# A change to a kernel

A Trainium2 kernel in raw Bass. Each change is traced through the code before it is run; then its result is given, and at the end why.

## The inputs

From the reference program:

~~~python
kernel_name = 'mk_gnn_resnorm_d4_gnn_r8_1d0580'
~~~

The reference program's inputs, by name, type and shape:

~~~text
x: float32 [6250, 64]
src: int32 [206250]
dst: int32 [206250]
edge_attr_16: float32 [206250, 16]
edge_attr_32: float32 [206250, 32]
L0_gnn_W1: float32 [160, 64]
L0_gnn_b1: float32 [64]
L0_gnn_W2: float32 [64, 64]
L0_gnn_b2: float32 [64]
L1_gnn_W_l: float32 [64, 64]
L1_gnn_b_l: float32 [64]
L1_gnn_W_r: float32 [64, 64]
L1_gnn_b_r: float32 [64]
L1_gnn_W_e: float32 [16, 64]
L1_gnn_att: float32 [4, 16]
L1_gnn_bias: float32 [64]
L1_gnn_gamma: float32 [64]
L1_gnn_beta: float32 [64]
L2_gnn_W: float32 [64, 64]
L2_gnn_a: float32 [128]
~~~

## The kernel

This version passes the check below. Parts that the changes do not touch are left out, as marked.

~~~python
import numpy as np
import concourse.bass as bass
from concourse import mybir
from contextlib import ExitStack
F32 = mybir.dt.float32
BF16 = mybir.dt.bfloat16
I32 = mybir.dt.int32
ALU = mybir.AluOpType
ACT = mybir.ActivationFunctionType
AX = mybir.AxisListType.X
P = 128
N = 6250
E = 206250
D = 64
HEADS = 4
B = 7
Q = 4
GQ = 8
FOUR = 4
U = 16
NB = -(-E // (P * B))
NT = NB * B
ETILES = -(-E // P)
RB = -(-NT // P)
NTP = RB * P
# ... lines 26 to 30 left out
HI = -(-(N + 1) // P)
# ... lines 32 to 42 left out
SP_TILES = 4
# ... lines 44 to 58 left out
ROW_W = 4 * P
PORTION = -(-SB // 5)
PORTIONS = [(0, PORTION), (PORTION, PORTION)] + [(2 * PORTION + k * (PORTION - 1), PORTION - 1) for k in range(3)]
# ... lines 62 to 67 stand in the diff
class Layer:
    def __init__(self, index, name, gathered, window, attr, heads, gather_table, window_table):
        self.index = index
        self.name, self.gathered, self.window, self.attr, self.heads = name, gathered, window, attr, heads
        self.gather_table, self.window_table = gather_table, window_table
        self.msg = D + heads
        self.row = D + 2 * heads
        self.parts = 3 if window == D else 1
        self.win_dt = BF16 if self.parts == 3 else F32
def in_slot(slot):
    return 16 * sum(min(B, ETILES - n * B) for n in range(slot, NB, GQ))
class Batch:
    def __init__(self, loop, c):
        self.loop, self.c = loop, c
        self.q = c % Q
        self.n = loop * U + c
        self.turn = loop * (U // Q) + c // Q
        self.gq = c % GQ
        self.gturn = loop * (U // GQ) + c // GQ
        self.four, self.fours = c // FOUR % 2, loop * (U // FOUR) + c // FOUR
        self.eights = loop * (U // (2 * FOUR)) + c // (2 * FOUR)
    def __add__(self, d):
        return Batch(self.loop, self.c + d)
    def exists(self):
        return not isinstance(self.n, int) or 0 <= self.n < NB
    def used(self, back=0):
        return self.n + 1 - back
    def landed(self, dmas=1):
        return (self.turn + 1) * (16 * dmas)
    def fours_landed(self):
        return (self.eights + 1) * 16
    def tiles(self):
        return min(B, ETILES - self.n * B) if isinstance(self.n, int) else B
    def rows_landed(self, index):
        return self.gturn * (16 * B) + 16 * self.tiles() + index * in_slot(self.gq)
    def landed_before(self, dmas=1):
        return self.turn * (16 * dmas)
def wait(eng, sem, count):
    if not isinstance(count, int) or count > 0:
        eng.wait_ge(sem, count)
def over_batches(first, step):
    for n in range(first, NB + 3):
# ... lines 110 to 121 stand in the diff
    return S["masks"][:, :, :, :].rearrange("p r a e -> p (r a e)")[0:M, NTP:2 * NTP]
# ... lines 123 to 131 left out
def edge_pass(nc, L, S, hist):
    soft = L.heads > 0
# ... lines 134 to 138 left out
    with ctx:
        def sb(name, shape, dt=F32):
            return ctx.enter_context(nc.sbuf_tensor(f"{L.name}_{name}", shape, dt))
        def pb(name, shape):
            return ctx.enter_context(nc.psum_tensor(f"{L.name}_{name}", shape, F32))
        def sem(name):
# ... lines 145 to 151 stand in the diff
        relv = rel[:].rearrange("p q (b e) -> p q b e", b=B)
        sums = [pb(f"sums{n}", [P, 512]) for n in range(2)]
# ... lines 154 to 156 left out
        rel_of, lane_of, lanes_of = (consts[:, o:o + w] for o, w in ((0, NT), (LANES, 1), (LANES, D // 2)))
# ... lines 158 to 164 stand in the diff
        if ax:
            attrT = sb("attrT", [P, 2, FOUR, len(groups), P])
        if soft:
# ... lines 168 to 171 left out
            msg = sb("msg", [P, Q, B, L.msg])
# ... lines 173 to 202 left out
        if per_batch:
            ring = 2 * per_batch
            hots = sb("hots", [P, max(ring * OCTET * (P + HI), PORTION * ROW_W if hist else 0)], BF16)
            hot_src = hots[:, 0:ring * OCTET * P].rearrange("p (q g e k) -> p q g e k", q=ring, g=OCTET // K2, k=K2)
            hot_key = hots[:, ring * OCTET * P:ring * OCTET * (P + HI)].rearrange(
                "p (q g e k) -> p q g e k", q=ring, g=OCTET // K2, k=K2)
# ... lines 209 to 214 stand in the diff
            step_rows = hots[:, 0:PORTION * ROW_W].rearrange("p (b w) -> p b w", w=ROW_W)
# ... lines 216 to 231 left out
        scan_at = turns_at + len(turns)
# ... lines 233 to 238 stand in the diff
        written = sem("written")
        sums_made = sem("sums_made")
        sums_copied = sem("sums_copied")
# ... lines 242 to 248 stand in the diff
            attr_in = [sem(f"attr_in{q}") for q in range(2)]
        if soft:
            edges_in = [sem(f"edges_in{q}") for q in range(Q)]
# ... lines 252 to 260 left out
# ... lines 261 to 267 stand in the diff
# ... lines 268 to 290 left out
        def step_groups(n):
            return [(h, k + g, g) for h, (k, m) in enumerate(PORTIONS) for g in range(m)
# ... lines 293 to 298 stand in the diff
        def _(sp):
            def load_rel(r):
                if r.exists() and r.c % 2 == 0:
                    wait(sp, masks_made, r.used(Q - 1))
# ... lines 303 to 321 stand in the diff
                    sp.dma_start(Tv[bass.ds(o.n, 1), :, :].rearrange("a p w -> p (a w)"),
# ... lines 323 to 382 left out
            def later_writes(n):
# ... lines 384 to 390 left out
                if n in fills:
                    k = KP * fills.index(n) // len(fills)
# ... lines 393 to 398 stand in the diff
# ... lines 399 to 402 left out
            sp.wait_ge(written, 16 * (4 + 2 * HEADS * hist))
        @block.gpsimd
# ... lines 405 to 416 stand in the diff
                pool.wait_ge(back_copied, max(g + 1 for g, some in enumerate(backs) if any(row == r for _, row in some)))
# ... lines 418 to 422 left out
        def _(dve):
            def one_hots(b):
# ... lines 425 to 432 left out
                else:
                    nc.vector.tensor_tensor(hot[:, b.q, :, :], relv[:, b.q, :, :],
# ... lines 435 to 442 stand in the diff
                wait(dve, gathered[b.gq], b.rows_landed(L.index))
                wait(dve, z_made, b.used())
                if H == 1:
                    wait(dve, logits_turned, b.used(1))
                if not soft:
                    wait(dve, sums_made, b.used(Q))
# ... lines 449 to 492 left out
            def count_nodes(n):
# ... lines 494 to 500 left out
                        nc.vector.tensor_scalar(node_lo[:, g % 2, e, :], S["iota"][:, :], step_lo[:, k + e:k + e + 1], None,
                                                ALU.is_equal)
                        last = nc.vector.tensor_scalar(node_hi[:, g % 2, e, :], S["iota"][:, 0:HI], step_hi[:, k + e:k + e + 1],
                                                       step_edges[:, k + e:k + e + 1], ALU.is_equal, ALU.mult)
# ... lines 505 to 511 left out
                if n == RANK_AT[3]:
# ... lines 513 to 519 stand in the diff
                if soft and d.exists():
# ... lines 521 to 540 left out
                if soft and (i + 2).exists():
# ... lines 542 to 548 stand in the diff
                    dve.wait_ge(tails_in, 16 * len(PASS_TAILS))
                    for c, (_, k) in enumerate(PASS_TAILS):
                        last = widen(v, L, wide[0:k, c, :, :], tails[0:k, c, :, :])
                    last.then_inc(wide_made, 1)
# ... lines 553 to 606 left out
                    v.tensor_scalar(minus_lanes[:, :], S["iota"][0:1, :], -1.0, None, ALU.mult).then_inc(step_found, 1)
# ... lines 608 to 633 left out
            dve.wait_ge(placed, 1)
# ... lines 635 to 640 stand in the diff
            def copy_sums(b):
                wait(act, sums_made, b.used())
# ... lines 643 to 655 left out
            def exponentiate(b):
                wait(act, diff_ready, b.used())
                wait(act, sums_made, b.used(Q))
                wait(act, stored[b.q], b.landed_before())
                act.activation(outv[:, b.q, :, L.msg:L.row],
                               max_in[(b.q + 1) % 2][:, 0:B * H].rearrange("p (b h) -> p b h", h=H), ACT.Copy)
# ... lines 662 to 667 stand in the diff
                h, e = at // HALF_OCTETS, at % HALF_OCTETS * OCTET
# ... lines 669 to 673 left out
                act.activation(halves[h % 2][:, :, e:e + OCTET], build_of[at % len(banks)].rearrange("p e h -> p h e"), ACT.Copy).then_inc(blocks_copied, 1)
# ... lines 675 to 699 left out
            def copy_cols(n):
                for h, q, g in step_groups(n):
                    act.wait_ge(groups_made, q + 1)
                    for to, a in ((S["src_lo"][:, q * P:(q + 1) * P], 0), (S["keys"][:, q * P:(q + 1) * P], 1),
                                  (rho[:, g, :], 2)):
                        if h and a == 2:
                            act.wait_ge(tiles_hot, h + 1)
# ... lines 707 to 715 stand in the diff
                if soft and d.exists():
# ... lines 717 to 722 stand in the diff
                    copy_octet(p, 0)
# ... lines 724 to 735 left out
        def _(pe):
# ... lines 737 to 743 stand in the diff
                w = L.window
                if ax:
                    wait(pe, attr_in[b.four], b.fours_landed())
                for t0, nt in groups or [(0, B)]:
# ... lines 748 to 750 left out
                                  S["attr_w"][ax][0:nt * ax, 0:nt * w], start=True, stop=True)
# ... lines 752 to 758 stand in the diff
                wait(pe, max_ready, b.used())
                if isinstance(b.n, int):
                    wait(pe, act_done, min(b.n + 2, NB))
                else:
                    wait(pe, act_done, b.used(-1))
# ... lines 764 to 770 left out
            def make_sums(b):
# ... lines 772 to 776 left out
                else:
                    wait(pe, gathered[b.gq], b.rows_landed(L.index))
                wait(pe, sums_copied, b.used(2))
                for j in range(B):
                    if soft:
                        rhs = msg[:, b.q, j, :]
                    elif L.window:
# ... lines 784 to 790 stand in the diff
                for h, (k, m) in enumerate(PORTIONS):
# ... lines 792 to 902 left out
class Chain:
    def __init__(self, eng, sem):
        self.eng, self.sem, self.count = eng, sem, 0
    def __call__(self, instruction):
        instruction.then_inc(self.sem, 1)
        self.count += 1
        self.eng.wait_ge(self.sem, self.count)
def prepare(nc, L, S, A):
    ctx = ExitStack()
    with ctx:
        def sb(name, shape, dt=F32):
            return ctx.enter_context(nc.sbuf_tensor("prep_" + name, shape, dt))
        def sem(name):
            return ctx.enter_context(nc.semaphore("prep_" + name))
        rows = {k: sb(k + "_rows", [P, RB, P], I32) for k in ("src", "dst")}
        f = {k: sb(k + "_f", [P, RB, P]) for k in ("src", "dst", "rel", "hi", "lo")}
        hi_int = sb("hi_int", [P, RB, P], I32)
# ... lines 920 to 925 stand in the diff
        starts = sb("starts", [RB, P])
# ... lines 927 to 940 left out
        chain_v = sem("chain_v")
# ... lines 942 to 945 left out
# ... lines 946 to 951 stand in the diff
        ones_made = sem("ones_made")
        dst_ready, rel_ready, rel_made, src_made = sem("dst_ready"), sem("rel_ready"), sem("rel_made"), sem("src_made")
        turned_in = [sem(f"turned_in{c}") for c in range(NCH)]
        x_in = sem("x_in")
        w1_in = sem("w1_in")
        scores_ps = ctx.enter_context(nc.psum_tensor("prep_scores", [P, 512], F32))
# ... lines 958 to 980 left out
        def _(sp):
# ... lines 982 to 1000 left out
            for dst, src in ((S["w1"][:, 0:D], A["L0_gnn_W1"][0:D, :]),
                             (S["w1"][:, D:2 * D], A["L0_gnn_W1"][D:2 * D, :]),
                             (S["bias0"][:, D:2 * D], A["L0_gnn_b1"].unsqueeze(0).to_broadcast([P, D]))):
# ... lines 1004 to 1010 stand in the diff
            sp.dma_start(S["first_dram"][0:NTP].rearrange("(r q) -> r q", q=P), borders[:, 0, :]
# ... lines 1012 to 1021 left out
            with nc.allow_non_contiguous_dma(reason="the two halves of a, once"):
                sp.dma_start(S["a2"][:, :], A["L2_gnn_a"].rearrange("(s f) -> f s", s=2)).then_inc(params_in, 16)
# ... lines 1024 to 1027 left out
            sp.wait_ge(rel_made, 1)
            view = S["rel_rows"].rearrange("(r q e) -> q r e", q=P, e=P)
# ... lines 1030 to 1036 stand in the diff
                         ).then_inc(back_in, 16)
            for dst, o in ((last_a, 0), (last_b, 1)):
                sp.dma_start(dst[:, :], S["last_dram"][o:o + NT].unsqueeze(0).to_broadcast([D + HEADS, NT])
                             ).then_inc(back_in, 16)
            sp.wait_ge(tile_rows_made, 1)
# ... lines 1042 to 1050 stand in the diff
            pool.memset(rows["src"][:, RB - 1, :], 0).then_inc(cleared, 1)
# ... lines 1052 to 1057 left out
            chain(pool.affine_select(out=S["ident"][:, :], in_=S["ident"][:, :], compare_op=ALU.not_equal, fill=1.0,
                                     base=0, pattern=[[-1, P]], channel_multiplier=1))
            chain(pool.memset(S["tri"][:, :], 1.0))
            chain(pool.affine_select(out=S["tri"][:, :], in_=S["tri"][:, :], compare_op=ALU.is_gt, fill=0.0,
                                     base=0, pattern=[[1, HI]], channel_multiplier=-1))
# ... lines 1063 to 1079 left out
            g.tensor_tensor(masks[:, :, 0, 1:P], f["rel"][:, :, 0:P - 1], f["rel"][:, :, 1:P], ALU.subtract)
            g.tensor_tensor(masks[:, :, 1, 0:P - 1], f["rel"][:, :, 0:P - 1], f["rel"][:, :, 1:P], ALU.subtract
                            ).then_inc(borders_marked, 1)
        @block.vector
        def _(dve):
            v = nc.vector
            chain = Chain(dve, chain_v)
            def split_dst():
                chain(v.tensor_scalar(hi_int[:, :, :], f["dst"][:, :, :], 1.0 / P, 127.0 / 256.0, ALU.mult,
                                      ALU.subtract))
                chain(v.tensor_copy(f["hi"][:, :, :], hi_int[:, :, :]))
# ... lines 1091 to 1096 stand in the diff
                chain(v.scalar_tensor_tensor(out=tile_lo[:, :], in0=pair_f[:, :], scalar=-float(P), in1=tile_f[:, :],
# ... lines 1098 to 1100 left out
                v.scalar_tensor_tensor(out=tile_rows[:, :, 2 * P:3 * P], in0=f["hi"][:, :, :], scalar=float(P),
                                       in1=bc(pair_f[:, :], 2, [P, RB, P]), op0=ALU.mult, op1=ALU.add)
            def row_dst_lo():
                v.tensor_tensor(tile_rows[:, :, 3 * P:4 * P], f["lo"][:, :, :], bc(tile_lo[:, :], 2, [P, RB, P]), ALU.add)
# ... lines 1105 to 1113 left out
            v.tensor_copy(S["iota"][:, :], iota_i[:, :])
# ... lines 1115 to 1128 left out
            v.tensor_tensor(f["rel"][:, :, :], f["dst"][:, :, :], f["dst"][:, :, 0:1].to_broadcast([P, RB, P]),
                            ALU.subtract).then_inc(rel_ready, 1)
# ... lines 1131 to 1136 stand in the diff
                    made.on_vector(dve, c, in_chunk[c])
# ... lines 1138 to 1141 left out
            dve.wait_ge(w3_turned, 1)
# ... lines 1143 to 1149 stand in the diff
            v.scalar_tensor_tensor(out=ends[:, :], in0=ends[:, :], scalar=float(1 << 20), in1=borders[:, 0, :],
                                   op0=ALU.mult, op1=ALU.add).then_inc(carries_made, 1)
            dve.wait_ge(carries_turned, 1)
            v.tensor_copy(S["carry_row"][:, :], scores_ps[:, 2 * P:2 * P + RB])
            v.tensor_tensor(S["through"][:, :], last_a[:, :], last_b[:, :], ALU.is_equal)
        @block.scalar
        def _(act):
            def tables(chunks):
                for c in chunks:
                    made.on_scalar(act, c)
# ... lines 1160 to 1168 stand in the diff
            made.all_stored(act)
        @block.tensor
        def _(pe):
            def tables(chunks):
                for c in chunks:
                    pe.wait_ge(turned_in[c], 16)
                    projection.on_tensor(pe, projection.numbers("table", c))
# ... lines 1176 to 1178 left out
            pe.transpose(scores_ps[0:RB, P:2 * P], f["dst"][:, :, P - 1], S["ident"][:, :]).then_inc(borders_turned, 1)
# ... lines 1180 to 1190 stand in the diff
    def __init__(self, nc, ctx, S, ps):
        def sb(name, shape, dt=F32):
            return ctx.enter_context(nc.sbuf_tensor("rank_" + name, shape, dt))
        def sem(name):
            return ctx.enter_context(nc.semaphore("rank_" + name))
        self.nc, self.S = nc, S
        self.ones, self.upto, self.before = sb("ones", [HI, P]), sb("upto", [HI, P]), sb("before", [HI, 1])
        self.last, self.first, self.whole = sb("last", [P, HI]), sb("first", [P, HI]), sb("whole", [P, HI], I32)
        self.tile_l, self.tile_f, self.batch = sb("tile_l", [P, HI]), sb("tile_f", [P, HI]), sb("batch", [P, HI])
        self.ps = ps
        self.scanned, self.summed, self.added, self.turned = sem("scanned"), sem("summed"), sem("added"), sem("turned")
    def scan_counts(self, chain):
        v, S = self.nc.vector, self.S
# ... lines 1204 to 1212 left out
        v, S = self.nc.vector, self.S
# ... lines 1214 to 1223 left out
        v, S = self.nc.vector, self.S
        chain(v.tensor_scalar(self.whole[:, :], self.tile_l[:, :], 1.0 / B, 3.0 / B, ALU.mult, ALU.subtract))
        chain(v.tensor_copy(self.batch[:, :], self.whole[:, :]))
        chain(v.scalar_tensor_tensor(out=self.last[:, :], in0=self.tile_l[:, :], scalar=-float(P), in1=self.last[:, :],
                                     op0=ALU.mult, op1=ALU.add))
        chain(v.scalar_tensor_tensor(out=self.last[:, :], in0=self.last[:, :], scalar=float(B), in1=self.tile_l[:, :],
                                     op0=ALU.mult, op1=ALU.add))
# ... lines 1231 to 1237 left out
        ps, S, upto = self.ps, self.S, self.upto
# ... lines 1239 to 1243 left out
        self.nc, self.S, self.jobs = nc, S, jobs
        self.turned = [ctx.enter_context(nc.psum_tensor(f"{name}_turned{n}", [D, SG * P], F32)) for n in range(2)]
# ... lines 1246 to 1306 left out
NCH = len(CHUNKS)
# ... lines 1308 to 1314 left out
        self.nc, self.L, self.S, self.projection = nc, L, S, projection
        n = L.name
        self.table = ctx.enter_context(nc.sbuf_tensor(n + "_table", [P, 2, CHUNK, L.cols], F32))
# ... lines 1318 to 1325 left out
        v, L, q = self.nc.vector, self.L, c % 2
# ... lines 1327 to 1346 left out
        L, q = self.L, c % 2
# ... lines 1348 to 1352 left out
        for part in range(2):
# ... lines 1354 to 1358 left out
        L, q = self.L, c % 2
# ... lines 1360 to 1377 left out
        self.nc, self.L, self.S, self.projection = nc, L, S, projection
        self.filled = ctx.enter_context(nc.semaphore("gat_filled"))
        self.stored = ctx.enter_context(nc.semaphore("gat_scores_out"))
        self.turned, self.copied = (ctx.enter_context(nc.semaphore("gat_scores_" + n)) for n in ("turned", "copied"))
# ... lines 1382 to 1405 left out
def node_view(table):
    return table.rearrange("(k p) w -> p k w", p=P)
# ... lines 1408 to 1410 left out
    tiles, last = S["tiles_by_half"], SB - 1
# ... lines 1412 to 1415 left out
def dense(nc, L, S, nxt):
    soft = L.heads > 0
# ... lines 1418 to 1420 left out
    with ctx:
        def sb(name, shape, dt=F32):
            return ctx.enter_context(nc.sbuf_tensor(f"{L.name}_d_{name}", shape, dt))
        def sem(name):
            return ctx.enter_context(nc.semaphore(f"{L.name}_d_{name}"))
        node_sums = sb("node_sums", [P, K * L.row])
        sums = node_sums[:, :].rearrange("p (k w) -> p k w", k=K)
# ... lines 1428 to 1432 left out
        through = S["through"][0:M, TA:NT]
# ... lines 1434 to 1436 left out
        if soft:
# ... lines 1438 to 1444 left out
# ... lines 1445 to 1452 stand in the diff
        scattered = S["scattered"]
        done = L.index + 1
# ... lines 1455 to 1588 left out
                        projection.on_tensor(pe, projection.numbers("table", t))
# ... lines 1590 to 1814 left out
        before = m * len(DVE_UNITS) + sum(w < u for w in DVE_UNITS)
# ... lines 1816 to 1820 left out
def soft_layer(nc, L, S, nxt):
    J, CE, SW = len(SOFT_SPANS), CHUNKS_EACH, SPAN_HALVES * P
    ctx = ExitStack()
    with ctx:
        def sb(name, shape, dt=F32):
            return ctx.enter_context(nc.sbuf_tensor(f"gsoft_{name}", shape, dt))
        def pb(name):
            return ctx.enter_context(nc.psum_tensor(f"gsoft_{name}", [P, 512], F32))
        def sem(name):
            return ctx.enter_context(nc.semaphore(f"gsoft_{name}"))
        X, nodes, H = S["X"], S["work"], scored_nodes(S)
        ring = sb("ring", [P, RING, SPAN_HALVES, UNITS, P], BF16)
# ... lines 1833 to 1839 stand in the diff
        heavy, gate = slots(high, 0, W_SLOTS), slots(high, W_SLOTS * SW, 2)
# ... lines 1841 to 1844 left out
        tiles, before, gates = S["tiles_by_half"], sb("before", [SB, P]), sb("gates_made", [SB, P])
# ... lines 1846 to 1874 left out
        rows_out = [sem(f"rows_out{q}") for q in range(2)]
        chain_v = sem("chain_v")
# ... lines 1877 to 2120 left out
                v.tensor_scalar(levels[:, :], S["iota"][:, :], 1.0 / P, None, ALU.mult)
                chain(v.tensor_copy(lane[:, :], S["lanes"][:, 0:1]))
                chain(v.tensor_scalar(start_of[:, :], S["iota"][:, 0:SB], float(P), lane[:, 0:1], ALU.mult, ALU.add))
# ... lines 2124 to 2281 left out
assert sum(m for _, m in PARTS_OF) == KN
# ... lines 2283 to 2287 left out
    parts, first = [], 0
# ... lines 2289 to 2298 left out
        def sb(name, shape, dt=F32):
            return ctx.enter_context(nc.sbuf_tensor(f"{L.name}_{name}", shape, dt))
        def sem(name):
            return ctx.enter_context(nc.semaphore(f"{L.name}_{name}"))
        X, left = S["X"], S["work"]
        parts = sb("parts", [P, KN, 3 * W], BF16)
        block = sb("block", [P, SLOTS, HI, P], BF16)
        tiles = S["tiles_by_half"]
# ... lines 2307 to 2312 left out
        same = sb("same", [P, 2, P])
# ... lines 2314 to 2327 left out
        turned, homes_made = sem("turned"), sem("homes_made")
        chain_v, placed = sem("chain_v"), sem("placed")
        multiplied, parts_added, joins_made = sem("multiplied"), sem("parts_added"), sem("joins_made")
        joined, copied = sem("joined"), sem("copied")
# ... lines 2332 to 2450 left out
            v.tensor_copy(slot[:, :], S["iota"][:, :])
            split(2)
            v.tensor_scalar(start_of[:, :], S["iota"][:, 0:H], float(P), None, ALU.mult)
# ... lines 2454 to 2523 left out
def build(nc, A, out):
    def dram(name, shape, dt=F32):
        return nc.dram_tensor(name, shape, dt, kind="Internal").ap()
# ... lines 2527 to 2533 left out
    with ctx:
        def sb(name, shape, dt=F32):
            return ctx.enter_context(nc.sbuf_tensor(name, shape, dt))
# ... lines 2537 to 2548 stand in the diff
# ... lines 2549 to 2563 left out
        for L in layers:
# ... lines 2565 to 2569 left out
        for L, weights, cols, bias in zip(layers, ("w1", "wlr", "w3"), (2 * D, 2 * D, 2), ("bias0", "bias1", None)):
# ... lines 2571 to 2601 left out
    return np.ascontiguousarray(padded.T)
# ... lines 2603 to 2609 stand in the diff
        arrays["in_" + name] = a
        A[name] = nc.dram_tensor("in_" + name, a.shape, mybir.dt.from_np(a.dtype), kind="ExternalInput").ap()
    for name, rows in (("attr_rows_32", feature_rows(np.asarray(inputs["edge_attr_32"]), 2, 4)),
                       ("attr_rows_16", feature_rows(np.asarray(inputs["edge_attr_16"]), 1, B))):
        arrays["in_" + name] = rows
        A[name] = nc.dram_tensor("in_" + name, rows.shape, F32, kind="ExternalInput").ap()
    for name, a in (("src_cols", tile_columns(np.asarray(inputs["src"]))), ("x_turned", node_columns(np.asarray(inputs["x"])))):
        arrays["in_" + name] = a
        A[name] = nc.dram_tensor("in_" + name, a.shape, mybir.dt.from_np(a.dtype), kind="ExternalInput").ap()
# ... lines 2619 to 2622 left out
~~~

## The check

Each version is built for the chip and then run in the instruction-level simulator with its race detector on. The run must end, and the outputs must be finite and agree with the reference within bounds. A version can fail by a data race, a semaphore race, a deadlock, NaN or inf, wrong values, a read of memory that it has not written, or a refusal by the build. The simulator fills memory that was never written with NaN and refuses most reads of bytes that still belong to an earlier tile. The race detector takes semaphore waits and drains, with what follows from them, as order. Queue order serves between TensorE's matmuls and transposes, except in the row-tile case below; on another engine it does not order a compute instruction's write after an earlier compute instruction's read, whatever the distance. It also counts as data races, when nothing orders them, two engines on one PSUM bank and 32-partition quadrant, reads included; two matmuls from different row tiles of one tiling mode into one bank and quadrant; and two Pool instructions in which different Q7 cores both read or both write the same 16 partitions, the cores being counted from each operand's start partition. A wait on an engine's compute instruction covers its earlier compute instructions. Most reads of SBUF or PSUM bytes last written under another tensor's name are refused, padding included.

## Change 1, to the kernel above

~~~diff
--- before.py
+++ after.py
@@ -62,6 +62,13 @@
 assert PORTIONS[-1][0] + PORTIONS[-1][1] == SB
 LOAD_AT, HOT_AT, GROUPS_AT, KEYS_AT = (tuple(a + 8 * h for h in range(5)) for a in (8, 10, 11, 15))
 LOADS, GROUPS_EACH = 7, 4
+SLOTS_N = 2 * HI - 1
+BORDERS = HI - 1
+CROSS_GROUPS = [(h, min(B, BORDERS - h)) for h in range(0, BORDERS, B)]
+PIECES = [(k, min(2 * B, HI - k)) for k in range(0, HI, 2 * B)]
+PART = U * B
+PARTS_N = -(-NB // U)
+WIN_Q, SAME_Q = 2, 3
 COUNT_AT = 202
 COUNT_GROUPS = [(k, min(OCTET, SB - k)) for k in range(0, SB, OCTET)]
 RANK_AT = tuple(COUNT_AT + len(COUNT_GROUPS) + k for k in (3, 4, 6, 7))
@@ -110,12 +117,10 @@
         step(Batch(0, n))
 def bc(ap, axis, shape):
     return ap.unsqueeze(axis).to_broadcast(shape)
-def load_windows(nc, eng, L, S, win, win_in, b, tiles):
-    _, bases = nc.values_load_multi_w_load_instructions(
-        S["base_row"][0:1, bass.ds(b.n * B + tiles[0], len(tiles))], engines=[eng.engine], min_val=0, max_val=N,
-        skip_runtime_bounds_check_because="they are destinations, which lie in 0..N")
-    for j, base in zip(tiles, bases):
-        eng.dma_start(win[:, b.q, j, :], L.window_table[bass.ds(base, P), :]).then_inc(win_in[b.q], 16)
+def part_of(n):
+    return n // U, n // U % 2, n // (2 * U)
+def part_width(m):
+    return min(PART, NTP - m * PART)
 def state_of(S, M):
     return S["masks"][:, :, :, :].rearrange("p r a e -> p (r a e)")[0:M, 0:NTP]
 def top_of(S, M):
@@ -145,7 +150,7 @@
             return ctx.enter_context(nc.semaphore(f"{L.name}_{name}"))
         G = sb("G", [P, GQ, B * L.gathered])
         rel = sb("rel", [P, Q, B * P], BF16)
-        same = sb("same", [P, Q, B, P])
+        same = sb("same", [P, SAME_Q, B, P])
         out_rows = sb("out_rows", [P, Q, B * L.row])
         Gv = G[:].rearrange("p q (b w) -> p q b w", b=B)
         outv = out_rows[:].rearrange("p q (b w) -> p q b w", b=B)
@@ -158,7 +163,11 @@
         steps2_of = consts[:, STEPS2:CONSTS].rearrange("p (e k) -> p e k", k=K2)
         if L.window:
             hot = sb("hot", [P, Q, B, P], L.win_dt)
-            win = sb("win", [P, Q, B, L.parts * L.window], L.win_dt)
+            table = sb("slots", [P, SLOTS_N, L.parts * L.window], L.win_dt)
+            win = sb("win", [P, WIN_Q, B, L.parts * L.window], L.win_dt)
+            slot_ring = sb("slot_ring", [1, 2, PART], I32)
+        src_ring = sb("src_ring", [P, 2, PART], I32)
+        if L.window:
             z = [pb(f"z{n}", [P, 512]) for n in range(2)]
             zs = sb("zs", [P, Q, B * L.window])
             act_out = sb("act_out", [P, Q, B * L.window]) if soft else zs
@@ -209,6 +218,8 @@
             area = hots[:, :].bitcast(F32)
         else:
             area = sb("area", [P, TA])
+        if L.window:
+            kept = hots[:, 0:B * L.parts * L.window].rearrange("p (h w) -> p h w", h=B)
         if hist:
             node_lo, node_hi = (hots[:, o:o + 2 * OCTET * w].rearrange("p (q e w) -> p q e w", q=2, e=OCTET)
                                 for o, w in ((0, P), (2 * OCTET * P, HI)))
@@ -233,6 +244,7 @@
         backs_at = scan_at + (3 if soft else 1)
         gathered = [S[f"gathered{q}"] for q in range(GQ)]
         rel_in = [sem(f"rel_in{q}") for q in range(Q // 2)]
+        parts_in = [sem(f"parts_in{q}") for q in range(2)]
         stored = [sem(f"stored{q}") for q in range(Q)]
         placed, att_placed = sem("placed"), sem("att_placed")
         masks_made = sem("masks_made")
@@ -242,7 +254,8 @@
         z_added = sem("z_added")
         act_done = sem("act_done")
         if L.window:
-            win_in = [sem(f"win_in{q}") for q in range(Q)]
+            table_in = [sem(f"table_in{g}") for g in range(len(PIECES))]
+            borders_made, win_made = sem("borders_made"), sem("win_made")
             hot_made = sem("hot_made")
             z_made = sem("z_made")
         if ax:
@@ -261,7 +274,7 @@
             msg_ready = sem("msg_ready")
         tails_in, turned, turns_copied, scanned = sem("tails_in"), sem("turned"), sem("turns_copied"), sem("scanned")
         back, back_copied, chain_t = sem("back"), sem("back_copied"), sem("chain_t")
-        wide_made, tops_shifted, faded = sem("wide_made"), sem("tops_shifted"), sem("faded")
+        wide_made, tops_shifted, faded = (sem(n) if soft else None for n in ("wide_made", "tops_shifted", "faded"))
         hots_made = sem("hots_made")
         blocks_made = sem("blocks_made")
         blocks_copied = sem("blocks_copied")
@@ -293,6 +306,8 @@
                     if g // GROUPS_EACH == n - GROUPS_AT[h]]
         def group_cols(q):
             return build_ps[:, 0:3 * P] if q % 2 else count_ps[:, P:4 * P]
+        def landed_rows(b):
+            return Batch(b.n // U, b.n % U).gturn * (16 * B) + 16 * min(B, ETILES - b.n * B) + L.index * in_slot(b.n % GQ)
         relD = S["rel_rows"]
         Tv = S["T_" + L.name].rearrange("(n p b) w -> n p (b w)", p=P, b=B)
         @block.sync
@@ -303,19 +318,33 @@
                     sp.dma_start(rel[:, r.q:r.q + 2, :].rearrange("p q w -> p (q w)"),
                                  relD[bass.ds(r.n * (B * P), 2 * B * P)].unsqueeze(0).to_broadcast([P, 2 * B * P])
                                  ).then_inc(rel_in[r.q // 2], 16)
+            def load_part(m):
+                if m >= PARTS_N:
+                    return
+                q, w = m % 2, part_width(m)
+                if m >= 2:
+                    done = Batch(0, (m - 1) * U - 1)
+                    sp.wait_ge(gathered[done.n % GQ], landed_rows(done))
+                    sp.wait_ge(win_made, done.used())
+                sp.dma_start(src_ring[:, q, 0:w], S["src_in"][:, m * PART:m * PART + w]).then_inc(parts_in[q], 16)
+                sp.dma_start(slot_ring[0:1, q, 0:w], S["slots"][m * PART:m * PART + w].unsqueeze(0)).then_inc(parts_in[q], 16)
+            def load_table(g):
+                k, m = PIECES[g]
+                sp.dma_start(table[:, 2 * k:2 * (k + m) - 1:2, :], node_view(L.window_table)[:, k:k + m, :]
+                             ).then_inc(table_in[g], 16)
             def step(i):
                 if not soft:
                     load_rel(i + 2)
                 b = i + 2
                 if b.exists():
                     if L.window:
-                        wait(sp, z_made, b.used(Q))
                         if ax and b.c % FOUR == 0:
                             wait(sp, z_made, b.used(FOUR + 1))
                             sp.dma_start(attrT[0:ax * groups[0][1], b.four, :, :, :].rearrange("r f g e -> r (f g e)"),
                                          S["attr"][ax][bass.ds(b.fours, 1), :, :].rearrange("n r e -> r (n e)")
                                          ).then_inc(attr_in[b.four], 16)
-                        load_windows(nc, sp, L, S, win, win_in, b, range(0, SP_TILES))
+                        if b.n % U == 4 and b.n > U:
+                            load_part(b.n // U + 1)
                 o = i + (-1 - sums_after)
                 if o.exists():
                     wait(sp, sums_copied, o.used())
@@ -393,6 +422,12 @@
                     m = KP * (fills.index(n) + 1) // len(fills) - k
                     sp.dma_start(node_view(S["C_" + L.name])[:, k:k + m, :],
                                  S["zeros"][:, :, 0:L.row].to_broadcast([P, m, L.row])).then_inc(written, 16)
+            load_part(0)
+            for g in range(2):
+                load_table(g)
+            load_part(1)
+            for g in range(2, len(PIECES)):
+                load_table(g)
             over_batches(-3 if soft else -2, step)
             for n in range(NB - Q, NB):
                 sp.wait_ge(stored[n % Q], Batch(0, n).landed())
@@ -405,12 +440,15 @@
         def _(pool):
             for n in range(NB):
                 b = Batch(0, n)
+                m, q, turn = part_of(n)
+                if n % U == 0:
+                    pool.wait_ge(parts_in[q], 32 * (turn + 1))
                 wait(pool, z_made, b.used(1 if soft or n < GQ else GQ - 2))
                 for j in range(b.tiles()):
-                    t = n * B + j
+                    t = n % U * B + j
                     pool.indirect_dma_start(
                         out=G[:, b.gq, j * L.gathered:(j + 1) * L.gathered], out_offset=None, in_=L.gather_table,
-                        in_offset=bass.IndirectOffsetOnAxis(ap=S["src_cols"][:, t:t + 1], axis=0)
+                        in_offset=bass.IndirectOffsetOnAxis(ap=src_ring[:, q, t:t + 1], axis=0)
                     ).then_inc(gathered[b.gq], 16)
             pool.wait_ge(written, 16 * (4 + 2 * HEADS * hist))
             for r in range(RA):
@@ -435,8 +473,8 @@
                                             bc(lane_of, 2, [P, B, P]), ALU.is_equal).then_inc(hot_made, 1)
             def same_destination(b):
                 wait(dve, rel_in[b.q // 2], b.landed())
-                wait(dve, sums_made, b.used(Q))
-                nc.vector.tensor_tensor(same[:, b.q, :, :], relv[:, b.q, :, :],
+                wait(dve, sums_made, b.used(SAME_Q))
+                nc.vector.tensor_tensor(same[:, b.n % SAME_Q, :, :], relv[:, b.q, :, :],
                                         bc(rel_of[:, bass.ds(b.n * B, B)], 2, [P, B, P]),
                                         ALU.is_equal).then_inc(masks_made, 1)
             def add_gathered(b):
@@ -513,7 +551,24 @@
                     ranks.find_tiles(dve, chain)
                 if n == RANK_AT[3] + 1:
                     ranks.find_rows(chain)
+            def mix_borders(g):
+                if not 0 <= g < len(CROSS_GROUPS):
+                    return
+                h, m = CROSS_GROUPS[g]
+                for k in sorted({h // (2 * B), (h + m) // (2 * B)}):
+                    dve.wait_ge(table_in[k], 16)
+                if g:
+                    dve.wait_ge(borders_made, g)
+                w = L.parts * L.window
+                odd = table[:, 2 * h + 1:2 * (h + m):2, :]
+                nc.vector.tensor_tensor(kept[:, 0:m, :], table[:, 2 * h:2 * (h + m) - 1:2, :],
+                                        bc(S["stays"][:, h:h + m], 2, [P, m, w]), ALU.mult)
+                tail_chain(nc.vector.tensor_tensor(odd, table[:, 2 * h + 2:2 * (h + m) + 1:2, :],
+                                                     bc(S["moves"][:, h:h + m], 2, [P, m, w]), ALU.mult))
+                nc.vector.tensor_tensor(odd, odd, kept[:, 0:m, :], ALU.add).then_inc(borders_made, 1)
+            tail_chain = Chain(dve, chain_t)
             def step(i):
+                mix_borders(i.n + 2)
                 if not soft and (i + 1).exists():
                     one_hots(i + 1)
                 p, d = i + (-1), i + (-2)
@@ -542,7 +597,6 @@
                     one_hots(i + 2)
                 if isinstance(i.n, int) and i.n >= turns_at:
                     carry_tails(i.n)
-            tail_chain = Chain(dve, chain_t)
             def carry_tails(n):
                 v, through = nc.vector, S["through"]
                 if soft and n == turns_at:
@@ -635,6 +689,8 @@
             if soft:
                 nc.vector.tensor_copy(att_of, S["att_bc"][:, :]).then_inc(att_placed, 1)
                 dve.wait_ge(att_placed, 1)
+            if not soft:
+                mix_borders(0)
             over_batches(-2 if soft else -1, step)
         @block.scalar
         def _(act):
@@ -662,6 +718,19 @@
                 act.activation(msg[:, b.q, :, D:D + H],
                                diff[:, b.q, :].rearrange("p (b h) -> p b h", h=H), ACT.Exp)
                 act.activation(weight_in[(b.q + 1) % 2], diff[:, b.q, :], ACT.Exp).then_inc(weights_ready, 1)
+            def copy_windows(b):
+                m, q, turn = part_of(b.n)
+                if b.n % U == 0:
+                    act.wait_ge(parts_in[q], 32 * (turn + 1))
+                at = b.n % U * B
+                _, slots = nc.values_load_multi_w_load_instructions(
+                    slot_ring[0:1, q, at:at + B], engines=[act.engine], min_val=0, max_val=SLOTS_N - 1,
+                    skip_runtime_bounds_check_because="they are sums of two blocks of destinations, each in 0..HI-1")
+                act.wait_ge(borders_made, min(b.n + 1, len(CROSS_GROUPS)))
+                wait(act, z_made, b.used(WIN_Q))
+                for j, s in enumerate(slots):
+                    last = act.activation(win[:, b.n % WIN_Q, j:j + 1, :], table[:, bass.ds(s, 1), :], ACT.Copy)
+                last.then_inc(win_made, 1)
             def copy_octet(b, k):
                 wait(act, blocks_made, octet(b, k + 1))
                 at, loops = half_of(b, k)
@@ -707,9 +776,6 @@
                         act.activation(to, group_cols(q)[:, a * P:(a + 1) * P], ACT.Copy).then_inc(cols_copied, 1)
             def step(i):
                 w = i + 2
-                if L.window and w.exists():
-                    wait(act, z_made, w.used(Q))
-                    load_windows(nc, act, L, S, win, win_in, w, range(SP_TILES, B))
                 p, d = i + (-1), i + (-2)
                 if not soft and d.exists() and builds(d):
                     copy_octet(d, per_batch - 1)
@@ -717,6 +783,8 @@
                     exponentiate(d)
                 if L.window and i.exists():
                     nonlinear(i)
+                if L.window and w.exists():
+                    copy_windows(w)
                 if soft and d.exists() and builds(d):
                     copy_octet(d, per_batch - 1)
                 if p.exists() and builds(p):
@@ -737,7 +805,7 @@
             ident = S["ident"]
             def make_z(b):
                 wait(pe, hot_made, b.used())
-                wait(pe, win_in[b.q], b.landed(B))
+                wait(pe, win_made, b.used())
                 wait(pe, act_done if soft else z_added, b.used(2))
                 if soft:
                     wait(pe, msg_ready, b.used(3))
@@ -752,7 +820,7 @@
                     for j in range(t0, t0 + nt):
                         for part in range(L.parts):
                             last = pe.matmul(z[b.q % 2][:, j * w:(j + 1) * w], hot[:, b.q, j, :],
-                                             win[:, b.q, j, part * w:(part + 1) * w],
+                                             win[:, b.n % WIN_Q, j, part * w:(part + 1) * w],
                                              start=not ax and part == 0, stop=True, skip_group_check=True)
                 last.then_inc(z_made, 1)
             def turn_max(b):
@@ -784,7 +852,7 @@
                         rhs = act_out[:, b.q, j * D:(j + 1) * D]
                     else:
                         rhs = Gv[:, b.gq, j, :]
-                    last = pe.matmul(sums[b.q % 2][:, j * L.msg:(j + 1) * L.msg], same[:, b.q, j, :], rhs,
+                    last = pe.matmul(sums[b.q % 2][:, j * L.msg:(j + 1) * L.msg], same[:, b.n % SAME_Q, j, :], rhs,
                                      start=True, stop=True)
                 last.then_inc(sums_made, 1)
             def sum_edges(n):
@@ -920,6 +988,10 @@
         rel_bf = S["rel_bf"]
         masks = S["masks"]
         borders = sb("borders", [RB, 2, P], I32)
+        border_hi = sb("border_hi", [RB, 2, P], I32)
+        slot_rows = sb("slot_rows", [RB, P], I32)
+        below_first = sb("below_first", [P, RB, P], BF16)
+        crosses, is_block = sb("crosses", [P, RB]), sb("is_block", [P, RB, BORDERS], BF16)
         next_first = sb("next_first", [RB, P], I32)
         last_before = sb("last_before", [RB, P], I32)
         ends = sb("ends", [RB, P])
@@ -946,6 +1018,8 @@
         ident_made = sem("ident_made")
         weights_cleared = sem("weights_cleared")
         rows_out, borders_out, bounds_out = sem("rows_out"), sem("borders_out"), sem("bounds_out")
+        slots_made, lo_ready, crossings_found, crossings_summed = (sem("slots_made"), sem("lo_ready"), sem("crossings_found"),
+                                                                   sem("crossings_summed"))
         borders_turned, borders_made, carries_made = sem("borders_turned"), sem("borders_made"), sem("carries_made")
         carries_turned = sem("carries_turned")
         back_in = sem("back_in")
@@ -1004,7 +1078,6 @@
                 sp.dma_start(dst, src).then_inc(w1_in, 16)
             for c in range(1, NCH):
                 turned_chunk(c)
-            sp.dma_start(S["src_cols"][:, :], A["src_cols"]).then_inc(x_in, 16)
             sp.dma_start(S["first_dram"][NTP:NTP + 1].unsqueeze(0), one_int[0:1, 0:1]).then_inc(bounds_out, 16)
             sp.dma_start(S["last_dram"][0:1].unsqueeze(0), one_int[0:1, 1:2]).then_inc(bounds_out, 16)
             sp.wait_ge(borders_made, 1)
@@ -1030,7 +1103,8 @@
             sp.dma_start(view, rel_bf[:, :, :]).then_inc(rows_out, 16)
             sp.wait_ge(borders_out, 16 * 2)
             sp.wait_ge(bounds_out, 16 * 2)
-            sp.dma_start(S["base_row"][0:1, :], S["first_dram"][0:NTP].unsqueeze(0)).then_inc(back_in, 16)
+            sp.wait_ge(slots_made, 1)
+            sp.dma_start(S["slots"].rearrange("(r q) -> r q", q=P), slot_rows[:, :]).then_inc(rows_out, 16)
             sp.dma_start(next_first[:, :], S["first_dram"][1:NTP + 1].rearrange("(r q) -> r q", q=P)
                          ).then_inc(back_in, 16)
             sp.dma_start(last_before[:, :], S["last_dram"][0:NTP].rearrange("(r q) -> r q", q=P)
@@ -1042,9 +1116,9 @@
             sp.dma_start(S["tile_rows"].rearrange("(r q) w -> q r w", q=P), tile_rows[:, :, :]
                          ).then_inc(S["tile_rows_out"], 16)
             sp.wait_ge(params_in, 16 * PARAMS)
-            sp.wait_ge(back_in, 80)
-            sp.wait_ge(x_in, 16 * (NCH + 1))
-            sp.wait_ge(rows_out, 16)
+            sp.wait_ge(back_in, 64)
+            sp.wait_ge(x_in, 16 * NCH)
+            sp.wait_ge(rows_out, 32)
         @block.gpsimd
         def _(pool):
             pool.memset(rows["dst"][:, RB - 1, :], N)
@@ -1091,6 +1165,7 @@
             def find_dst_lo():
                 chain(v.scalar_tensor_tensor(out=f["lo"][:, :, :], in0=f["hi"][:, :, :], scalar=-float(P),
                                              in1=f["dst"][:, :, :], op0=ALU.mult, op1=ALU.add))
+                dve.sem_inc(lo_ready, 1)
             def split_tiles():
                 chain(v.tensor_scalar(tile_no[:, :], tile_f[:, :], 1.0 / P, 127.0 / 256.0, ALU.mult, ALU.subtract))
                 chain(v.tensor_copy(pair_f[:, :], tile_no[:, :]))
@@ -1131,6 +1206,9 @@
             dve.wait_ge(borders_turned, 1)
             v.tensor_copy(borders[:, :, :], scores_ps[0:RB, 0:2 * P].rearrange("r (a q) -> r a q", a=2)
                           ).then_inc(borders_made, 1)
+            chain(v.tensor_scalar(border_hi[:, :, :], scores_ps[0:RB, 0:2 * P].rearrange("r (a q) -> r a q", a=2), 1.0 / P,
+                                  127.0 / 256.0, ALU.mult, ALU.subtract))
+            v.tensor_tensor(slot_rows[:, :], border_hi[:, 0, :], border_hi[:, 1, :], ALU.add).then_inc(slots_made, 1)
             dve.wait_ge(w1_in, 48)
             for c in range(NCH):
                 if c < len(in_chunk):
@@ -1143,7 +1221,17 @@
             v.tensor_copy(w3T[:, :], scores_ps[0:D, 0:D]).then_inc(w3_copied, 1)
             dve.wait_ge(scores_made, 1)
             v.tensor_copy(S["w3"][:, D:D + 2], scores_ps[0:D, P:P + 2])
-            dve.wait_ge(back_in, 80)
+            v.tensor_tensor(below_first[:, :, :], bc(S["iota"][:, :], 1, [P, RB, P]),
+                            bc(f["lo"][:, :, 0], 2, [P, RB, P]), ALU.is_lt)
+            v.tensor_tensor(is_block[:, :, :], bc(S["iota"][:, 0:BORDERS], 1, [P, RB, BORDERS]),
+                            bc(f["hi"][:, :, 0], 2, [P, RB, BORDERS]), ALU.is_equal)
+            chain(v.tensor_tensor(crosses[:, :], f["hi"][:, :, P - 1], f["hi"][:, :, 0], ALU.subtract))
+            v.tensor_tensor(is_block[:, :, :], is_block[:, :, :], bc(crosses[:, :], 2, [P, RB, BORDERS]), ALU.mult
+                            ).then_inc(crossings_found, 1)
+            dve.wait_ge(crossings_summed, 1)
+            chain(v.tensor_copy(S["moves"][:, :], scores_ps[:, 3 * P:3 * P + BORDERS]))
+            v.tensor_scalar(S["stays"][:, :], S["moves"][:, :], -1.0, 1.0, ALU.mult, ALU.add)
+            dve.wait_ge(back_in, 64)
             v.tensor_tensor(starts[:, :], last_before[:, :], borders[:, 0, :], ALU.not_equal)
             chain(v.tensor_tensor(ends[:, :], next_first[:, :], borders[:, 0, :], ALU.is_equal))
             chain(v.tensor_tensor(ends[:, :], ends[:, :], starts[:, :], ALU.max))
@@ -1160,9 +1248,10 @@
                     made.store(act, c)
             act.wait_ge(edges_in, 16 * 6)
             act.activation(f["src"][:, :, :], rows["src"][:, :, :], ACT.Copy).then_inc(src_made, 1)
-            act.wait_ge(rel_ready, 1)
-            act.activation(rel_bf[:, :, :], f["rel"][:, :, :], ACT.Copy).then_inc(rel_made, 1)
-            tables(range(NCH))
+            tables(range(2))
+            act.wait_ge(lo_ready, 1)
+            act.activation(rel_bf[:, :, :], f["lo"][:, :, :], ACT.Copy).then_inc(rel_made, 1)
+            tables(range(2, NCH))
             act.wait_ge(borders_marked, 1)
             both = masks[:, :, :, :].rearrange("p r a e -> p (r a e)")
             act.activation(both, both, ACT.Copy, scale=BIG / FAR_NODES)
@@ -1180,11 +1269,16 @@
             pe.wait_ge(w1_in, 48)
             tables(range(NCH))
             pe.wait_ge(params_in, 16 * PARAMS)
-            pe.wait_ge(borders_made, 1)
+            pe.wait_ge(slots_made, 1)
             pe.transpose(scores_ps[0:D, 0:D], S["w3"][:, 0:D], S["ident"][0:D, 0:D]).then_inc(w3_turned, 1)
             pe.wait_ge(w3_copied, 1)
             pe.matmul(scores_ps[0:D, P:P + 2], w3T[:, :], S["a2"][:, :], start=True, stop=True
                       ).then_inc(scores_made, 1)
+            pe.wait_ge(crossings_found, 1)
+            for r in range(RB):
+                last = pe.matmul(scores_ps[:, 3 * P:3 * P + BORDERS], below_first[:, r, :], is_block[:, r, :], start=r == 0,
+                                 stop=r == RB - 1)
+            last.then_inc(crossings_summed, 1)
             pe.wait_ge(carries_made, 1)
             pe.transpose(scores_ps[:, 2 * P:2 * P + RB], ends[:, :], S["ident"][0:RB, 0:RB]).then_inc(carries_turned, 1)
 class Rank:
@@ -1445,8 +1539,9 @@
             weight = sb("weight", [P, 2, K, H])
             shifted, weighed = sem("shifted"), sem("weighed")
         ps = [ctx.enter_context(nc.psum_tensor(f"{L.name}_c_ps{n}", [P, SG * P], F32)) for n in range(2)]
-        tails_in, wide_made, turned, copied = sem("tails_in"), sem("wide_made"), sem("turned"), sem("copied")
-        chain_v, tops_shifted, faded, scanned = sem("chain_v"), sem("tops_shifted"), sem("faded"), sem("scanned")
+        tails_in, turned, copied = sem("tails_in"), sem("turned"), sem("copied")
+        chain_v, scanned = sem("chain_v"), sem("scanned")
+        wide_made, tops_shifted, faded = (sem(n) if soft else None for n in ("wide_made", "tops_shifted", "faded"))
         back, back_copied = sem("back"), sem("back_copied")
         carry_in = [sem(f"carry_in{c}") for c in range(NCH)]
         fetched = [S[f"fetched{c}"] for c in range(NCH)]
@@ -1833,7 +1928,7 @@
         ring_f = ring[:, :, :, :, :].rearrange("p n q h e -> p (n q h e)").bitcast(F32)
         low, high = S["src_lo"][:, :].bitcast(F32), S["keys"][:, :].bitcast(F32)
         work = S["work"][:, :, :].rearrange("p k f -> p (k f)")
-        cols = S["src_cols"][:, :].bitcast(F32)
+        cols = sb("cols", [P, NTP])
         def slots(area, first, n, w=SW):
             return area[:, first:first + n * w].rearrange("p (n e) -> p n e", n=n)
         drop, weight = slots(low, 0, T_SLOTS), slots(low, T_SLOTS * SW, E_SLOTS)
@@ -2537,12 +2632,12 @@
         row = D + 2 * HEADS
         S = {
             "X": sb("X", [P, KP, D]), "work": sb("work", [P, KN, D]),
-            "src_cols": sb("src_cols", [P, NTP], I32), "rel_bf": sb("rel_bf", [P, RB, P], BF16),
-            "base_row": sb("base_row", [1, NTP], I32),
+            "src_in": A["src_cols"], "slots": dram("slots", [NTP], I32),
+            "moves": sb("moves", [P, BORDERS], BF16), "stays": sb("stays", [P, BORDERS], BF16), "rel_bf": sb("rel_bf", [P, RB, P], BF16),
             "iota": sb("iota", [P, P], BF16), "lanes": sb("lanes", [P, P], BF16), "lanes2": sb("lanes2", [P, 2, P], BF16),
             "ident": sb("ident", [P, P]), "ident_bf": sb("ident_bf", [P, P], BF16),
             "tri": sb("tri", [HI, HI]), "ones": sb("ones", [P, P]), "counts": sb("counts", [HI, P]),
-            "through": sb("through", [D + HEADS, NT]), "carry_row": sb("carry_row", [P, RB], I32),
+            "through": sb("through", [D + HEADS, NT], BF16), "carry_row": sb("carry_row", [P, RB], I32),
             "degree": sb("degree", [P, HI]), "spans": sb("spans", [P, HI]), "last_row": sb("last_row", [P, HI], I32),
             "per_edge": sb("per_edge", [P, KN]),
             "step_t": sb("step_t", [P, SB]), "step_no": sb("step_no", [P, SB]), "tiles_by_half": sb("tiles_by_half", [SB, 2 * P]),
@@ -2603,7 +2698,8 @@
 def kernel(**inputs):
     import concourse.bacc as bacc
     from concourse.bass_utils import run_bass_kernel_spmd
-    nc = bacc.Bacc("TRN2", target_bir_lowering=False, num_devices=1)
+    nc = bacc.Bacc("TRN2", target_bir_lowering=False, num_devices=1,
+                   dynamic_dma_scratch_size=2048)
     arrays, A = {}, {}
     for name in INPUTS:
         a = np.ascontiguousarray(inputs[name])
~~~

### Trace

1. Hunks in order.
 - Constants: `SLOTS_N`, `CROSS_GROUPS`, `PIECES`, `PART`, `PARTS_N`, `WIN_Q`, `SAME_Q`.
 - `load_windows` goes; `part_of` and `part_width` come.
 - `same` drops to 3 slots and `win` to 2. New tiles: `table`, `slot_ring`, `src_ring`, and `kept` as a view of `hots`.
 - Semaphores `parts_in`, `table_in`, `borders_made`, `win_made` replace `win_in`; three others exist only if soft.
 - SP gets `load_part` and `load_table`; Pool reads `src_ring`.
 - DVE gets `mix_borders`, ACT `copy_windows`; PE waits `win_made` and indexes `n % 2`, `n % 3`.
 - Prep: `slot_rows`, `moves`, `stays`, `lo_ready`, a matmul group into `scores_ps`, `rel_bf` from `f["lo"]`, counts `back_in` 64, `x_in` NCH, `rows_out` 32.
 - `soft_layer` gets its own `cols`; `through` becomes BF16; the DMA scratch becomes 2048.

2. Numbers. HI = 49, BORDERS = 48, SLOTS_N = 97. NB = 231, NT = 1617, RB = 13, NTP = 1664. PIECES are (0,14), (14,14), (28,14), (42,7). CROSS_GROUPS are seven, the last (42,6). PART = 112, PARTS_N = 15.

3. Meaning of a slot. `slot_rows` is the first block plus the last block of a tile. An even slot 2h is block h; an odd slot 2h+1 mixes h and h+1. `x/128 - 127/256` converted to I32 gives k-0.496 to k+0.496, so block k under rounding to nearest, the constant `split_dst` already uses. The pad destination 6250 gives 48+48 = 96, the last slot. `moves` counts the crossing tile with `iota < lo` of its first edge. The tile that crosses needs lanes below that lo from h+1 and the others from h, provided a tile spans fewer than 128 nodes, which the old 128-row window needed too. At most one tile crosses a border, so `moves` is 0 or 1 and the bf16 mix is exact.

4. Does `rel` as `lo` break `same`? Equal lo within one tile means an equal node under the same span condition. `rel_of` must come from the same rows; its filling is in lines left out.

5. Table reads. Group g waits pieces `h // 14` and `(h+m) // 14`: for g=1 (7..14) both 0 and 1; for g=6 (42..48) only 3. Batch n holds tiles 7n..7n+6; tile t can cross only a border up to t, so groups 0..n suffice, and `borders_made >= min(n+1, 7)` gives them. Even slots up to 7n+7 are covered by the same DVE waits. At n=6 and later all pieces have been waited for. Rows 6250..6271 enter the table, but the old windows from base N read up to row 6377, so those rows were already operands of the matmul.

6. Inside `mix_borders`. `kept` is written, the product into `odd` is chained (its wait covers the earlier `kept` too), then the add increments `borders_made`. The next group waits `borders_made >= g` before it rewrites `kept`. The Trainium skill says a DVE read after write needs a semaphore; both are present. Closed by `tail_chain` and `dve.wait_ge(borders_made, g)`.

7. Does `kept` collide with `hots` users? It covers 1344 bf16 columns and is used in steps -2 to 4. The `hist` loads into `hots` begin at 8 by `LOAD_AT`, counting at 202. Where `builds` first holds is in lines left out. A soft layer that built from batch 0 would have PE reading these columns; the printed lines do not show it.

8. `win` ring. ACT writes slot n%2 after `z_made >= n-1`, so z of n-2, its last reader, is done. PE waits `win_made >= n+1`. Order on ACT: `copy_windows(w)` follows `nonlinear(i)`, with w = i+2, which needs z of i anyway. `make_z(i+2)` needs `act_done` or `z_added` of batch i, which `copy_windows` does not withhold. On DVE group n comes at the start of step n-2, ahead of that step's other waits; the non-soft pass starts at -1 and calls `mix_borders(0)` beforehand. No cycle.

9. `same` ring of 3. The write waits `sums_made >= n-2`, so sums of n-3 are done, and PE uses the same index. Could it deadlock? If `same_destination(i+2)` ran in soft step i, it would need sums of i-1, whose message comes from `d = i-2` one step later. Its call stands in lines left out; it repeats the `rel_in` wait by itself, so it is not plainly part of `one_hots`. No cycle is shown.

10. `load_part`. Parts 0 and 1 load first. Part 2 loads at b=20, part 14 at b=212, and b=228 asks for 15 and returns. Part 14 is 96 wide and needs 49 columns. For part 2, `done` is batch 15: gathered[7] at `gturn` 1, and `win_made >= 16`. Are gathers 12 to 14 covered? The direct wait names only batch 15, and DMA completion is not FIFO. Through `win_made`, z of 13 gives `z_added` of 11. In the non-soft pass `load_rel(20)` waits `masks_made >= 18`; `same_destination(17)` waited `sums_made >= 15`, hence batch 14's sums, which need its gathered rows. In the soft pass SP's earlier `wait(sp, sums_copied, o.used())` serves the same end, with `sums_after` left out. The non-soft suspicion closes.

11. `parts_in[q]` takes two DMAs per turn, 32, and both consumers wait 32*(turn+1). The next turn's DMAs are issued after gathered and `win_made` of the previous use, so both waiters have passed. No two turns mix.

12. Prep. PE overwrites `scores_ps` after `slots_made`, which follows both DVE reads of the borders. The crossings go to columns 384..431 of the same bank; `crossings_found` follows the DVE copy of `w3`, and `carries_made` follows the read of `moves`. `start` clears bits only, and no other group is open. `is_block` written then multiplied in place: the chained `crosses` between them waits. ACT waits `lo_ready` after two chunks; `find_dst_lo` runs as one of DVE's chunk jobs, its index left out. `back_in` now has four DMAs, 64. `rows_out` has two, 32.

13. Space in an edge pass, bytes per partition. Added: table 37248, rings 1792, `moves` and `stays` 192. Freed: `win` 5376, `same` 3584, `src_cols` 6656, `base_row` 6656, `through` 3234, scratch 14336. Added 39232, freed 39842, so the total falls by 610. Prep adds about 6.2 KB against larger savings. The smaller scratch limits SWDGE descriptors; a 128-row gather needs few, and the Trainium skill puts the rings over 16 partitions each, so 2 KiB holds many.

14. ACT reads `table` at a register offset, one 192-element row of bf16, into SBUF: legal operands. `cols` keeps its shape and size; who writes it first is in lines left out.

15. Weighing. No fault is met in the printed lines. The open places are the first `builds` batch against `kept`, the call place of `same_destination`, and soft coverage of the gathers. The riskiest new access is ACT's read of mixed slots, closed by `act.wait_ge(borders_made, min(b.n + 1, len(CROSS_GROUPS)))`. The forecast is a pass, with a data race as the likeliest miss.

Verdict before the run: it passes the check (chance of passing: 71 in 100).

### Result

The version passed the check. It also gave the right result on a Trainium2 chip.

## Why change 1 passed

A near version failed with a data race:

~~~text
PsumBankConflict: PSUM bank conflict (core 0): PE WRITE(prep_scores) and the earlier DVE READ(prep_scores) both use PSUM bank 0, partitions 0-31, and nothing orders them: the earlier instruction is DVE instruction #66 and engine PE is only synchronized with DVE instructions through #65.
Prior Instruction I-337 : DVE TensorCopy wait:S[prep_crossings_summed]>=1 out=[dt.bfloat16@moves_set:[[48, 128], [1, 48]]] in=[dt.float32@prep_scores_set+384:[[512, 128], [1, 48]]]  update:S[prep_chain_v]++1
[cut]
~~~

From that version to this one (the hunks that bear on the fault; 12 others are left out):

~~~diff
--- before.py
+++ after.py
@@ -1231,4 +1229,7 @@
             v.tensor_tensor(is_block[:, :, :], is_block[:, :, :], bc(crosses[:, :], 2, [P, RB, BORDERS]), ALU.mult
                             ).then_inc(crossings_found, 1)
+            dve.wait_ge(crossings_summed, 1)
+            chain(v.tensor_copy(S["moves"][:, :], scores_ps[:, 3 * P:3 * P + BORDERS]))
+            v.tensor_scalar(S["stays"][:, :], S["moves"][:, :], -1.0, 1.0, ALU.mult, ALU.add)
             dve.wait_ge(back_in, 64)
             v.tensor_tensor(starts[:, :], last_before[:, :], borders[:, 0, :], ALU.not_equal)
@@ -1237,7 +1238,4 @@
             v.scalar_tensor_tensor(out=ends[:, :], in0=ends[:, :], scalar=float(1 << 20), in1=borders[:, 0, :],
                                    op0=ALU.mult, op1=ALU.add).then_inc(carries_made, 1)
-            dve.wait_ge(crossings_summed, 1)
-            chain(v.tensor_copy(S["moves"][:, :], scores_ps[:, 3 * P:3 * P + BORDERS]))
-            v.tensor_scalar(S["stays"][:, :], S["moves"][:, :], -1.0, 1.0, ALU.mult, ALU.add)
             dve.wait_ge(carries_turned, 1)
             v.tensor_copy(S["carry_row"][:, :], scores_ps[:, 2 * P:2 * P + RB])
~~~

Among the reads that the change adds on the bank of `scores_ps` is the DVE copy of `S["moves"]` out of columns 384 to 431. PE later writes the carries transpose into columns 256 to 268 of the same tensor and bank. Columns that do not overlap are no protection: the Trainium skill says to guard PSUM by bank and quadrant, and the check counts reads as well.

Here the copy stands after `dve.wait_ge(crossings_summed, 1)` and before the instruction that increments `carries_made`. PE's `pe.wait_ge(carries_made, 1)` therefore covers the copy, since a wait on an engine's compute instruction covers its earlier compute instructions. In the other direction, `crossings_summed` on the last matmul orders PE's crossings before the read.

The near version made the copy after the `carries_made` increment and before `dve.wait_ge(carries_turned, 1)`. Its PE wait reached DVE only through #65, while the `crossings_summed` copy was #66, exactly as the message says. The message does not name the PE instruction; it is likely the carries transpose. The two hunks shown move the three lines up. The chip run gave the right result as well.

The trace in hindsight. Step 12 decided it: "`carries_made` follows the read of `moves`" is the order that the near version lacked. Step 15 named ACT's read of mixed slots as the riskiest access, whereas the near version broke in PSUM. The batch, part and semaphore counts recount as stated, and step 13's 39232 added, 39842 freed and 610 saved hold. Steps 4, 7, 9, 10 and 14 leaned on left-out lines, and step 13's adequacy of the 2 KiB scratch was a guess. The pass settles, for this run, the doubts over `kept`, the call place of `same_destination` and the soft gathers.

To carry over. When a new engine read of a PSUM bank is added, find the next TensorE write to that bank and quadrant, in any columns, and check that the semaphore it waits on is incremented at or after the new read, not before it, on a compute instruction or an explicit drain of the reading engine, or behind such a drain or a wait on such an instruction.
